# A change to a kernel

A Trainium2 kernel in raw Bass. Each change is traced through the code before it is run; then its result is given, and at the end why.

## The inputs

From the reference program:

~~~python
kernel_name = 'mk_adaln_d1_jaxref_r4_5d569c'
~~~

The reference program's inputs, by name, type and shape:

~~~text
L0_attn_x: float32 [4, 2048, 256]
L0_attn_head_dim_mask: int32 [128]
L0_attn_w_q: float32 [256, 128]
L0_attn_w_k: float32 [256, 128]
L0_attn_w_v: float32 [256, 128]
L0_attn_w_o: float32 [128, 256]
L0_ffn_shared_gate: float32 [512, 256]
L0_ffn_shared_up: float32 [512, 256]
L0_ffn_shared_down: float32 [256, 512]
L0_ffn_gate_w: float32 [8, 256, 512]
L0_ffn_up_w: float32 [8, 256, 512]
L0_ffn_down_w: float32 [8, 512, 256]
L0_ffn_router_w: float32 [8, 256]
L0_ffn_routing_bias: float32 [8]
L0_c: float32 [4, 256]
L0_wmod: float32 [256, 1536]
~~~

## The kernel

This version passes the check below. Parts that the changes do not touch are left out, as marked.

~~~python
from contextlib import ExitStack
import numpy as np
import concourse.bass as bass
from concourse import mybir
F32 = mybir.dt.float32
F32R = mybir.dt.float32r
BF16 = mybir.dt.bfloat16
I32 = mybir.dt.int32
U32 = mybir.dt.uint32
ALU = mybir.AluOpType
ACT = mybir.ActivationFunctionType
AX_X = mybir.AxisListType.X
P = 128
# ... lines 14 to 16 left out
def product(pe, out, l_hi, l_lo, r_hi, r_lo, first=True, last=True):
# ... lines 18 to 23 left out
def attention_phase(nc, d, x, cT_in, wmod, wqkv, wo, mask, router_w, router_bias):
    NB, S, H = x.shape
    D = P
    HC = H // P
    NT = S // P
    GQ = 256
    NG = S // GQ
    ALL = NB * NG
    SCALE = float(D) ** -0.5
    PAIR = 1024
    HALF = NT // 2
    RING = 3 * HALF
    QS = NG + 1
    with ExitStack() as ctx:
        sb = lambda n, s, t: ctx.enter_context(nc.sbuf_tensor(n, s, t))
        sem = lambda n: ctx.enter_context(nc.semaphore(n))
        s_pair = [ctx.enter_context(nc.psum_tensor(f"s_pair{i}", [P, PAIR], F32)) for i in range(2)]
        t_pair = ctx.enter_context(nc.psum_tensor("t_pair", [P, PAIR], F32))
        o_bank = ctx.enter_context(nc.psum_tensor("o_bank", [P, 512], F32))
        y_bank = ctx.enter_context(nc.psum_tensor("y_bank", [P, 512], F32))
        rows, ident = d.mod_rows, d.ident
        W = d.piece
        region = lambda n, s, t, o: nc.alloc_sbuf_tensor_at(n, s, t, offset=o)
        at = lambda k: d.z_at + 4 * S * k
        kT_hi, kT_lo = ([region(f"{n}{a}", [P, S], F32R, at(4 * a + k)) for a in range(2)]
                        for k, n in enumerate(("kT_hi", "kT_lo")))
        v_hi, v_lo = ([region(f"{n}{a}", [P, NT, D], F32R, at(4 * a + k + 2)) for a in range(2)]
                      for k, n in enumerate(("v_hi", "v_lo")))
        at = lambda k: d.w_shared_at + 4 * k
        XS = region("XS", [P, 3, 2, H], F32, at(0))
        w_hi, w_lo = (region(n, [P, HC, 3 * D], F32R, at(6 * H + 3 * D * HC * k)) for k, n in enumerate(("w_hi", "w_lo")))
        o = 6 * H + 6 * D * HC
        hT_hi, hT_lo = (region(n, [P, HC, GQ], F32R, at(o + HC * GQ * k)) for k, n in enumerate(("hT_hi", "hT_lo")))
# ... lines 57 to 90 stand in the diff
        negmax = sb("negmax", [P, 2], F32)
# ... lines 92 to 98 stand in the diff
        w_loaded, wo_loaded = sem("w_loaded"), sem("wo_loaded")
        x_in = [sem(f"x_in{i}") for i in range(3)]
# ... lines 101 to 103 left out
        mod_mm, mod_fix, row_fix, rows_moved = sem("mod_mm"), sem("mod_fix"), sem("row_fix"), sem("rows_moved")
        row_copied = sem("row_copied")
        wo_split = sem("wo_split")
# ... lines 107 to 111 left out
        s_mm, max_done, exp_done = sem("s_mm"), sem("max_done"), sem("exp_done")
# ... lines 113 to 115 left out
        y_mm, x1_done = sem("y_mm"), sem("x1_done")
# ... lines 117 to 142 left out
        def ring(G, k):
# ... lines 144 to 221 left out
            def normalise(m):
                pool.wait_ge(rstd_done, 2 * m + 2)
                for t in range(2):
                    pool.tensor_scalar(XS[:, m % 3, t, :], XS[:, m % 3, t, :], mv[:, m % 3, t, 0:1],
                                       rstd[:, m % 3, t:t + 1], ALU.subtract, ALU.mult).then_inc(xhat_done, 1)
# ... lines 227 to 291 left out
        def _(act):
# ... lines 293 to 342 left out
            def exps(G, c, h):
                t = 2 * G + c
                act.wait_ge(max_done, 4 * t + 4)
                act.activation(prob[:, c, PAIR * h:PAIR * h + PAIR], s_pair[h][:], ACT.Exp,
                               bias=negmax[:, c:c + 1], accum_out=esum[:, G % 2, c, h:h + 1]).then_inc(exp_done, 1)
            def high(G, c, h, i, n):
                act.wait_ge(t_mm, turned_at(G, c, h, i + n - 1))
                r = ring(G, HALF * h + 4 * i)
                act.activation(pT_hi[:, r:r + 4 * n, P * c:P * c + P],
                               t_pair[:, 512 * i:512 * (i + n)].rearrange("p (k q) -> p k q", q=P),
                               ACT.Copy).then_inc(t_hi, 1)
            def output_high(G):
                act.wait_ge(o_mm, G + 1)
                act.activation(oT_hi[:], o_bank[:, 0:GQ], ACT.Copy).then_inc(oT_hi_done, 1)
            def modulation_row(n):
                act.wait_ge(mod_mm, n + 2)
                act.activation(row_buf[:, n, :], o_bank[0:NB, :], ACT.Copy).then_inc(row_copied, 1)
            act.wait_ge(mod_mm, 1)
            act.wait_ge(w_split, 4)
            for G in range(ALL):
                m = G + NG
# ... lines 364 to 369 stand in the diff
                    modulation_row(0)
                if has_m(m):
# ... lines 372 to 387 left out
                    output_high(G - 1)
                high(G, 1, 0, 0, 1)
# ... lines 390 to 397 stand in the diff
                if m > NG:
                    pe.wait_ge(vq_lo_done, 2 * m)
                elif m >= 2:
                    pe.wait_ge(vt_done, 2 * m - 2)
                for t in range(2):
                    pe.wait_ge(xhat_done, 2 * m + t + 1)
                    for c in range(HC):
                        mm = pe.transpose(x_home(m)[:, GQ * c + P * t:GQ * c + P * t + P],
                                          XS[:, m % 3, t, P * c:P * c + P], ident[:])
                mm.then_inc(x_mm, 1)
            def project_rows(out, which, m):
                hi, lo = h_of(m)
                for c in range(HC):
                    mm = product(pe, out, w_hi[:, c, which * D:which * D + D], w_lo[:, c, which * D:which * D + D],
# ... lines 412 to 425 left out
            def turn_values(m):
                pe.wait_ge(v_copied, m - NG + 1)
                pe.wait_ge(vq_lo_done, 2 * m + 1)
                for t in range(2):
                    mm = pe.transpose(vq_home(m)[:, P * t:P * t + P], vt[:, m % 2, P * t:P * t + P], ident[:])
# ... lines 431 to 445 left out
            for w in range(2):
                for hc in range(HC):
                    for k in range(HC):
                        o = w * H + hc * P
                        mm = pe.matmul(o_bank[:, (w * HC + hc) * NB:(w * HC + hc + 1) * NB],
# ... lines 451 to 487 left out
            def turn(G, c, h):
                pe.wait_ge(exp_done, 4 * G + 2 * c + h + 1)
                for i in range(2):
                    if h == 1:
                        pe.wait_ge(t_lo, split_at(G, c, 0, i))
                    elif i == 0 and (G or c):
                        pe.wait_ge(t_lo, 6 * G + 3 * c)
                    for k in range(4):
                        o = PAIR * h + 512 * i + P * k
                        mm = pe.transpose(t_pair[:, 512 * i + P * k:512 * i + P * k + P], prob[:, c, o:o + P], ident[:])
                    mm.then_inc(t_mm, 1)
            def values(G, h):
# ... lines 500 to 507 left out
                for k in range(HALF * h, HALF * h + HALF):
                    mm = product(pe, o_bank[:, 0:GQ], v_hi[b % 2][:, k, :], v_lo[b % 2][:, k, :],
# ... lines 510 to 512 left out
            def project(G):
# ... lines 514 to 520 left out
                for c in range(2):
                    mm = product(pe, y_bank[:, H * c:H * c + H], oT_hi[:, P * c:P * c + P],
# ... lines 523 to 527 left out
            for G in range(ALL):
# ... lines 529 to 547 left out
                turn(G, 1, 0)
                if G + 1 < ALL:
                    scores(G + 1, 0, 0)
                if G >= 1:
                    project(G - 1)
# ... lines 553 to 562 stand in the diff
            def statistics(m):
                dve.wait_ge(x_in[m % 3], 16 * (m // 3 + 1))
# ... lines 565 to 569 left out
            def normalise(m):
                dve.wait_ge(rstd_done, 2 * m + 2)
                for t in range(2):
                    dve.tensor_scalar(XS[:, m % 3, t, :], XS[:, m % 3, t, :], mv[:, m % 3, t, 0:1],
                                      rstd[:, m % 3, t:t + 1], ALU.subtract, ALU.mult).then_inc(xhat_done, 1)
            def rows_low(m):
                dve.wait_ge(hT_hi_done, m + 1)
                hi, lo = h_of(m)
                dve.tensor_tensor(lo, vt[:, m % 2, :].rearrange("p (c q) -> p c q", c=HC), hi.bitcast(F32),
                                  ALU.subtract).then_inc(hT_lo_done, 1)
            def keys_low(m):
                dve.wait_ge(k_hi_done, m + 1)
                hi, lo = k_of(m)
                dve.tensor_tensor(lo, k_home(m), hi.bitcast(F32), ALU.subtract).then_inc(k_lo_done, 1)
# ... lines 584 to 658 left out
            def output_low(G):
                dve.wait_ge(oT_hi_done, G + 1)
                dve.tensor_tensor(oT_lo[:], o_bank[:, 0:GQ], oT_hi[:].bitcast(F32), ALU.subtract).then_inc(oT_lo_done, 1)
            def residual(G):
# ... lines 663 to 665 left out
                for c in range(2):
                    tile = XR[:, G % 3, c, :]
                    dve.scalar_tensor_tensor(out=tile, in0=y_bank[:, H * c:H * c + H],
                                             scalar=rden[:, G % 2, c:c + 1], in1=tile,
                                             op0=ALU.mult, op1=ALU.add).then_inc(x1_done, 1)
            def residual_statistics(G):
                for c in range(2):
                    dve.wait_ge(x1_done, 2 * G + c + 1)
                    dve.bn_stats(d.stats1[:, 2 * G + c, :], XR[:, G % 3, c, :]).then_inc(d.stats1_done, 1)
# ... lines 675 to 678 left out
            for G in range(ALL):
                m = G + NG
                if G == 4:
                    dve.wait_ge(d.router_split, 1)
                    dve.tensor_tensor(d.rw_both[:, :, d.E:2 * d.E], d.rw_raw[:], d.rw_both[:, :, 0:d.E].bitcast(F32),
                                      ALU.subtract).then_inc(d.router_split, 1)
# ... lines 685 to 688 left out
                    residual_statistics(G - 2)
                for b in range(NB - 1):
# ... lines 691 to 696 stand in the diff
                low(G, 0, 0, 1, 1)
                first_max(G, 1)
# ... lines 699 to 703 left out
                    values_low(m)
                if has_m(m + 3):
# ... lines 706 to 711 stand in the diff
                    first_max(G + 1, 0)
                if G >= 1:
# ... lines 714 to 724 stand in the diff
    pass
def inside(n, count):
    return not isinstance(n, int) or 0 <= n < count
def gated_blocks(ctx, nc, d, tag, count, H, I):
    HC, IC = H // P, I // P
    HALF_IC = IC // 2
    f = Namespace()
    sb = lambda n, s, t: ctx.enter_context(nc.sbuf_tensor(f"{tag}_{n}", s, t))
    sem = lambda n: ctx.enter_context(nc.semaphore(f"{tag}_{n}"))
# ... lines 734 to 753 stand in the diff
        return (aT_hi[:, at, :], aT_lo[:, at, :]) if at < 3 else (f.fourth[0][:], f.fourth[1][:])
    def up_home(k):
        return (u_bank, a_bank)[k % 2]
    def pe_turn_rows(pe, m, columns, rows, ready, value, free=None, taken=0):
# ... lines 758 to 760 left out
        elif inside(m - 1, count):
            pe.wait_ge(f.xT_lo_done, m)
        for c in range(columns):
            mm = pe.transpose(x_bank[:, P * c:P * c + P], rows(c), d.ident[:])
        mm.then_inc(f.xT_mm, 1)
    def pe_turn_two(pe, m, rows, ready, value):
        pe.wait_ge(ready, value)
        pe.wait_ge(f.xT_lo_done, m)
        for c in range(HC):
            for t in range(2):
                o = P * (2 * c + t)
                mm = pe.transpose(x_bank[:, o:o + P], rows(c, t), d.ident[:])
        mm.then_inc(f.xT_mm, 2)
    def pe_pair_gate_up(pe, m, k, weights, up_free, value, beside=iter(())):
# ... lines 775 to 777 left out
        flat = lambda t, c: t[:, k // 2 % 2, c, :, :].rearrange("p t n -> p (t n)")
        for out, hi, lo, done in ((g_bank, *weights[0], f.gate_mm), (up_home(k), *weights[1], f.up_mm)):
            if done is f.up_mm and inside(value - 1, count):
                pe.wait_ge(up_free, value)
            for i in range(HALF_IC):
                o = P * (HALF_IC * (k % 2) + i)
                for c in range(HC):
                    x_hi, x_lo = flat(xT_hi, c), flat(xT_lo, c)
                    w_hi, w_lo = hi(c)[:, o:o + P], lo(c)[:, o:o + P]
                    for n, (w, x) in enumerate(((w_hi, x_hi), (w_hi, x_lo), (w_lo, x_hi))):
                        mm = pe.matmul(out[:, 2 * P * i:2 * P * i + 2 * P], w, x, start=(c == 0 and n == 0),
                                       stop=(c == HC - 1 and n == 2))
                        if i == HALF_IC - 1 and c == HC - 1 and n == 2:
                            mm.then_inc(done, 1)
# ... lines 792 to 794 left out
    def pe_pair_down(pe, t, homes, weights, parts=(0, 1)):
        hi, lo = weights[2]
        for half in parts:
            a_hi, a_lo = aT_home(homes[half])
            for i in range(HALF_IC):
                c = HALF_IC * half + i
                o = 2 * P * i + P * t
                mm = product(pe, f.y_bank[t][:, 0:H], a_hi[:, o:o + P], a_lo[:, o:o + P],
                             hi(c), lo(c), c == 0, c == IC - 1)
# ... lines 804 to 812 stand in the diff
    def act_pair_products_high(act, m, at):
        act.wait_ge(f.prod_done, m + 1)
        act.activation(aT_home(at)[0], prod[:], ACT.Copy).then_inc(f.aT_hi_done, 1)
    def act_silu(act, m):
# ... lines 817 to 825 stand in the diff
                          ALU.subtract).then_inc(f.xT_lo_done, 2)
    def dve_pair_products_low(dve, m, at):
        dve.wait_ge(f.aT_hi_done, m + 1)
        dve.tensor_tensor(aT_home(at)[1], prod[:], aT_home(at)[0].bitcast(F32),
                          ALU.subtract).then_inc(f.aT_lo_done, 1)
    def dve_products(dve, m, up):
# ... lines 832 to 835 left out
        dve.tensor_tensor(prod[:], silu_g[:], up[:, 0:I], ALU.mult).then_inc(f.prod_done, 1)
# ... lines 837 to 839 left out
    f.act_both_high, f.act_two_high, f.act_silu = act_both_high, act_two_high, act_silu
    f.act_pair_products_high = act_pair_products_high
# ... lines 842 to 847 stand in the diff
    second = lambda k: d.stats1[:, tb, 3 * k + 2]
    gap, both, squares = d.mean_gap[:, tb], d.mean_sum[:, tb], d.squares[:, tb]
    dve.tensor_tensor(gap, mean(0), mean(1), ALU.subtract).then_inc(d.moments, 1)
    dve.tensor_tensor(both, mean(0), mean(1), ALU.add).then_inc(d.moments, 1)
    dve.tensor_tensor(squares, second(0), second(1), ALU.add).then_inc(d.moments, 1)
    dve.wait_ge(d.moments, 5 * b + 3)
    dve.scalar_tensor_tensor(out=gap, in0=gap, scalar=(d.row - 4) / 4.0, in1=gap,
                             op0=ALU.mult, op1=ALU.mult).then_inc(d.moments, 1)
    dve.wait_ge(d.moments, 5 * b + 4)
    dve.tensor_tensor(squares, squares, gap, ALU.add).then_inc(d.moments, 1)
def deviations(pool, d, b):
# ... lines 859 to 863 left out
    pool.tensor_tensor(d.rstd[:, tb], d.mean_gap[:, tb], d.minus_half[:], ALU.pow).then_inc(d.rstd_done, 1)
def offsets(dve, d, first, last):
    tb = slice(d.TB * first, d.TB * last + d.TB)
    dve.wait_ge(d.rstd_done, 2 * last + 2)
    dve.scalar_tensor_tensor(out=d.offset[:, tb], in0=d.mean_sum[:, tb], scalar=-0.5, in1=d.rstd[:, tb],
                             op0=ALU.mult, op1=ALU.mult).then_inc(d.offset_done, 1)
def keep_busy(pe, d, out, n):
    for _ in range(n):
        pe.matmul(out[:, 0:4 * P].rearrange("p (k n) -> p k n", k=4), d.before[:],
                  d.ones[:].unsqueeze(1).to_broadcast([P, 4, P]), start=True, stop=True)
def columns_of(parts, lo_at, o, n):
    return lambda c: parts[:, o + n * c:o + n * c + n], lambda c: parts[:, lo_at + o + n * c:lo_at + o + n * c + n]
def ffn_phase(nc, d, out):
    E, I, W, ROW = d.E, d.I, d.piece, d.row
    H = ROW - 4
    HC, IC = H // P, I // P
    NB, NT, TB = d.NB, d.NT, d.TB
    T = P * NT
    STEPS = d.steps
    ALL = STEPS + d.extra
# ... lines 884 to 887 left out
    GROUPS = len(d.groups)
    GS = STEPS // GROUPS
    RING = d.ring
# ... lines 891 to 896 left out
    for i in range(LATE):
# ... lines 898 to 903 left out
        first = len(chunk_order)
# ... lines 905 to 909 left out
    PIECE = I
    PIECES = 4 * W // PIECE
    Z, rows = d.Z, d.mod_rows
    with ExitStack() as ctx:
        sb = lambda n, s, t: ctx.enter_context(nc.sbuf_tensor(n, s, t))
        sem = lambda n: ctx.enter_context(nc.semaphore(n))
        f = gated_blocks(ctx, nc, d, "f", L0 + LATE, H, I)
        w_hi_done, w_lo_done = sem("w_hi_done"), sem("w_lo_done")
        x_bank, l_bank, r_bank = f.bank[3], f.bank[6], f.bank[7]
        rw_both, bias = d.rw_both, d.bias_col
        rw_hi = rw_both[:, :, 0:E]
        spare = d.spare
# ... lines 922 to 930 stand in the diff
        f.fourth = [nc.alloc_sbuf_tensor_at(n, [P, I], F32R, offset=more_at + 4 * (2 * H + I * k))
                    for k, n in enumerate(("aT_hi3", "aT_lo3"))]
        o = 2 * H + 2 * I
        late_norm = of_two(more[:, o:o + 2 * H])
        assert o + 2 * H <= SLOT
        h = more[:, SLOT:SLOT + 4 * ROW].rearrange("p (s t h) -> p s t h", s=2, t=2)
        o = SLOT + 4 * ROW
        y, late_vt = (of_two(more[:, o + 2 * H * k:o + 2 * H * k + 2 * H]) for k in range(2))
        assert o + 4 * H <= 2 * SLOT
        rstd, offset = d.rstd, d.offset
# ... lines 941 to 950 left out
        slot = rest
        best1, code1, best2, code2, total, gap, place2 = (
            sb(n, [P, GS, 2], F32) for n in ("best1", "code1", "best2", "code2", "total", "gap", "place2"))
        base = sb("base", [P, GROUPS + 1, E], F32)
# ... lines 955 to 962 left out
        behind = h_rows[PLAN_GROUP % RING].rearrange("p s t h -> p (s t h)")[:, 0:B * E].rearrange(
# ... lines 964 to 967 left out
        expert_of = sb("expert_of", [1, B + 1], F32)
        packed = sb("packed", [1, PACKS], F32)
# ... lines 970 to 976 stand in the diff
        logit_done, prob_done = sem("logit_done"), sem("prob_done")
        route, rank_mm, placed = sem("route"), sem("rank_mm"), sem("placed")
        sent = [sem(f"sent{i}") for i in range(RING)]
# ... lines 980 to 997 left out
        def at(j):
# ... lines 999 to 1007 left out
        def experts(eng, j):
            at_pack = at(j // 2 if isinstance(j, int) else half(j, 0))
            packed = eng.value_load(d.table[0:1, 1, at_pack], min_val=0, max_val=E ** 4 - 1)
            return [(packed >> (LOG_E * k)) & (E - 1) for k in range(4)]
        def raw_half(e, n):
            parts = d.w_all[:, ds(e & 1, 1) if not isinstance(e, int) else slice(e, e + 1), 0:2 * W].bitcast(F32)
            return parts.rearrange("p o (a n) -> p (o a) n", n=I)[:, :, I // 2 * n:I // 2 * n + I // 2]
        def of_half(t, n):
# ... lines 1016 to 1026 stand in the diff
            return STEPS + s if s < d.extra else L0 + s - d.extra
        def single_norm(s):
# ... lines 1029 to 1036 left out
        def _(sp):
            sp.dma_start(rows[:, :, 0:H], d.mod_d.rearrange("o (b n) -> o b n", b=NB)[:, :, 3 * H:4 * H]
                         .to_broadcast([P, NB, H])).then_inc(gate_loaded, 16)
            for j in range(2):
                for k in range(HC):
                    src = d.mod_d.rearrange("o (b j c p) -> p (o j) c b", b=NB, j=4, c=HC)[:, j + 1, k, :]
                    sp.dma_start(d.mod_cols[:, j, k, :], src, allow_slow_non_contiguous=True).then_inc(gate_loaded, 16)
# ... lines 1044 to 1051 left out
            def load_weights(e, k, n):
                o = n * k
                part, at_w = (o // W) % 2, o % W
# ... lines 1055 to 1059 left out
            for e in range(E):
                row = sp.value_load(free_i[0:1, e:e + 1], min_val=0, max_val=d.all_rows - 2 * P)
# ... lines 1062 to 1101 left out
        def _(pool):
# ... lines 1103 to 1118 left out
            def load(j, par):
                row = pool.value_load(d.table[0:1, 0, at(j)], min_val=0, max_val=d.all_rows - 2 * P)
# ... lines 1121 to 1146 left out
        def _(act):
            def normalise(m):
                if m % TB == 0:
                    act.wait_ge(offset_done, m // TB + 1)
                    for k in (m // TB, m // TB + NB // 2):
                        act.wait_ge(x_loaded[k], 16)
# ... lines 1153 to 1162 stand in the diff
                n = STEPS + s
                act.activation(single_norm(s), Z[:, d.home(n), :], ACT.Identity, scale=rstd[:, n:n + 1],
                               bias=offset[:, n:n + 1]).then_inc(single_done, 1)
            def single_high(s):
                m = step_of(s)
                b = (STEPS + s) // TB
                act.wait_ge(f.xT_mm, m + 1)
                if s == 0:
                    act.wait_ge(gate_loaded, 80)
                if s >= 2:
                    act.wait_ge(f.xT_lo_done, step_of(s - 2) + 1)
                for c in range(HC):
                    act.activation(single_vt(s)[:, P * c:P * c + P], x_bank[:, P * c:P * c + P], ACT.Identity,
                                   scale=d.mod_cols[:, 1, c, b:b + 1], bias=d.mod_cols[:, 0, c, b:b + 1]
                                   ).then_inc(vt_done, 1)
                act.wait_ge(vt_done, HC * s + HC)
                act.activation(f.pair_rows(f.xT_hi, m), single_vt(s).rearrange("p (c t) -> p c t", t=P),
                               ACT.Copy).then_inc(f.xT_hi_done, 1)
            def split_high(j, n, e):
                if isinstance(e, int):
                    act.wait_ge(sent[1], ONCE * (GROUPS // RING))
                    act.wait_ge(d.w_ready, 64)
                else:
# ... lines 1186 to 1196 stand in the diff
                elif n + 3 < ALL:
                    normalise_single(n + 3 - STEPS)
                if n >= 1:
                    f.act_pair_products_high(act, n - 1, home(n - 1))
                if n + 2 < STEPS:
                    act.wait_ge(logit_mm, n // 2 + 1)
                    f.act_both_high(act, n + 2, n + 2)
# ... lines 1204 to 1210 left out
                if n < STEPS and n % 2 == 0:
# ... lines 1212 to 1214 left out
                    act.activation(logits_T[:], l_bank[0:2 * E, :], ACT.Identity, bias=bias[:]).then_inc(logit_copied, 1)
# ... lines 1216 to 1267 left out
        def _(pe):
            def router(n):
                def small(part, c, low):
# ... lines 1271 to 1275 left out
                    mm = pe.matmul(l_bank[0:2 * E, o:o + 2 * P], rw_both[:, c, :], x, start=(c == 0), stop=(c == HC - 1))
# ... lines 1277 to 1281 left out
            def turn_logits(n):
                pe.wait_ge(logit_copied, n // 2 + 1)
                for i in range(2):
                    for part in range(2):
                        o = 2 * P * part + P * i
                        k = 2 * E * (2 * i + part)
                        mm = pe.transpose(l_bank[:, k:k + 2 * E], logits_T[:, o:o + P], d.ident[0:2 * E, 0:2 * E])
                mm.then_inc(logit_turned, 1)
            def ranks(g):
# ... lines 1291 to 1294 left out
                pe.matmul(r_bank[:, 0:wide], d.before[:], picks, start=True, stop=False)
                for s in range(1, 2 * size):
                    pe.matmul(r_bank[:, E * s:wide], d.ones[:], picks[:, 0:wide - E * s], start=False,
                              stop=s == 2 * size - 1)
                for t in range(2 * size):
                    mm = pe.matmul(r_bank[:, wide:wide + E], d.ones[:], picks[:, E * t:E * t + E],
                                   start=(t == 0), stop=(t == 2 * size - 1))
# ... lines 1302 to 1308 stand in the diff
                    s = tile_of(m) - STEPS
                    after_single = s not in (0, d.extra)
                    f.pe_turn_rows(pe, m, HC, lambda c: single_norm(s)[:, P * c:P * c + P], single_done, s + 1,
                                   vt_done if after_single else None, HC * s)
# ... lines 1313 to 1330 left out
            def down_pair(m):
                pe.wait_ge(f.aT_lo_done, m + 2)
# ... lines 1333 to 1346 stand in the diff
                if n % 2 and n >= 3:
                    down_pair(n - 3)
                if n % GS == 1 and 1 <= n // GS <= GROUPS:
                    ranks(n // GS - 1)
                routed = n < STEPS and n % 2 == 0
# ... lines 1352 to 1357 stand in the diff
            whole = lambda parts, g: lambda c: parts[:, HC * g + c, :]
            current = [(whole(d.w_cur_hi, g), whole(d.w_cur_lo, g)) for g in range(2)]
# ... lines 1360 to 1388 left out
            for k in range(2):
                pe.wait_ge(f.aT_lo_done, last + k + 1)
                for t in range(2):
                    if k == 0:
                        bank_free(last + t)
                    f.pe_pair_down(pe, t, (home(last), home(last + 1)), shared_weights, (k,))
# ... lines 1395 to 1407 stand in the diff
                dve.tensor_tensor(f.pair_rows(f.xT_lo, m), single_vt(s).rearrange("p (c t) -> p c t", t=P),
                                  f.pair_rows(f.xT_hi, m).bitcast(F32), ALU.subtract).then_inc(f.xT_lo_done, 1)
            def add_logits(n):
                dve.wait_ge(logit_turned, n // 2 + 1)
                parts = l_bank[:, 0:8 * E].rearrange("p (q k e) -> p q e k", k=2, e=E)
                pair = logits[:, n % GS:n % GS + 2, :, :].rearrange("p t s e -> p (t s) e")
                dve.tensor_reduce(pair, parts, AX_X, ALU.add).then_inc(logit_done, 1)
            def gated(m):
# ... lines 1416 to 1418 left out
                dve.tensor_tensor(gys[m >= L0][:, m % 2, :], f.y_bank[m % 2][:, 0:H], rows[:, tile_of(m) // TB, 0:H],
                                  ALU.mult).then_inc(f.y_out, 1)
            def shared_out(m):
                dve.wait_ge(f.y_out, shared_count(m))
                z = Z[:, d.home(tile_of(m)), :]
                dve.tensor_tensor(z, gys[m >= L0][:, m % 2, :], z, ALU.add).then_inc(gy_done, 1)
# ... lines 1425 to 1456 left out
            def scores(g):
                first, size = d.groups[g]
# ... lines 1459 to 1546 left out
            def split_low(j, n, e):
                dve.wait_ge(w_hi_done, 2 * j + n + 1)
                dve.tensor_tensor(of_half(d.w_cur_lo, n), raw_half(e, n), of_half(d.w_cur_hi, n).bitcast(F32),
                                  ALU.subtract).then_inc(w_lo_done, 1)
            def gate_chunk(k):
# ... lines 1552 to 1556 left out
                dve.tensor_tensor(slots[:, k % SLOTS], slots[:, k % SLOTS], gate, ALU.mult).then_inc(gated_done, 1)
            def output_chunk(k):
# ... lines 1559 to 1562 left out
                dve.tensor_tensor(own, own, slots[:, k % SLOTS], ALU.add).then_inc(out_done, 1)
            def add_late(i):
                k = chunk_order.index((ALL + i) // C)
                m = L0 + i
                dve.wait_ge(f.y_mm, m + 1)
                dve.wait_ge(y_sum[k % SLOTS], 16 * (k // SLOTS + 1))
# ... lines 1569 to 1582 stand in the diff
                    offsets(dve, d, NB - 1, NB - 1)
                if n + 3 < STEPS:
                    scale(n + 3)
                if n >= 3:
                    gated(n - 3)
                if n + 3 < STEPS:
                    shift(n + 3)
# ... lines 1590 to 1620 left out
            def step(j, par):
                if par == 0:
                    who[:] = experts(dve, j)
                first = isinstance(j, int) and j == 0
# ... lines 1625 to 1676 left out
    d.ident = sb("ident", [P, P], F32)
    d.minus_half = sb("minus_half", [P, 16], F32)
    d.before = sb("before", [P, P], BF16)
# ... lines 1680 to 1704 left out
        H = d.row - 4
# ... lines 1706 to 1719 left out
def layer(nc, x, mask, cT_in, wmod, wqkv, wo, shared_gate, shared_up, shared_down, router_w, router_bias,
          gate_w, up_w, down_w, out):
    d = Namespace()
    NB, S, H = x.shape
# ... lines 1724 to 1726 left out
    d.NB, d.NT, d.E = NB, T // P, E
# ... lines 1728 to 1733 left out
    I = shared_gate.shape[2]
    d.piece = H * I // P
    d.row = H + 4
    d.TB = S // P
    d.early = NB // 2
    d.steps = T // P // 2
    d.extra = 10
    d.ring = 4
    chunk = 4
    d.groups = [(n, chunk) for n in range(0, d.steps, chunk)]
# ... lines 1744 to 1752 left out
    with ExitStack() as ctx:
        sb = lambda n, s, t: ctx.enter_context(nc.sbuf_tensor(n, s, t))
        sem = lambda n: ctx.enter_context(nc.semaphore(n))
        d.mod_rows = sb("mod_rows", [P, NB, 3 * H], F32)
        d.stats1 = sb("stats1", [P, T // P, 6], F32)
        d.mean_gap, d.mean_sum, d.squares, d.rstd, d.offset = (
            sb(n, [P, T // P], F32) for n in ("mean_gap", "mean_sum", "squares", "rstd1", "offset1"))
# ... lines 1760 to 1766 left out
        d.x_loaded = [sem(f"x_loaded{b}") for b in range(NB)]
# ... lines 1768 to 1770 left out
        d.router_loaded, d.router_split, d.offset_done = sem("router_loaded"), sem("router_split"), sem("offset_done")
# ... lines 1772 to 1776 left out
        d.Z = nc.alloc_sbuf_tensor_at("Z", [P, T // P, H], F32, offset=d.z_at)
        d.w_shared = nc.alloc_sbuf_tensor_at("w_shared", [P, 6 * d.piece], F32R, offset=d.w_shared_at)
        d.first_half = (0, NB // 2)
        batches = [b + NB // 2 * k for b in range(NB // 2) for k in range(2)]
        d.home = lambda n: d.TB * batches.index(n // d.TB) + n % d.TB
        def load_rows(sp, b):
            t = d.home(d.TB * b)
# ... lines 1784 to 1798 stand in the diff
        d.pad = sb("pad", [P, d.row], F32)
        d.block_rows = sb("block_rows", [P, d.pairs, 2], F32)
        d.table = sb("table", [1, 2, d.blocks], I32)
        d.ends_i = sb("ends_i", [1, E], I32)
        d.I = I
        ffn_phase(nc, d, out.rearrange("b (p t) h -> b p t h", p=P))
def kernel(**inputs):
# ... lines 1806 to 1809 left out
    H = a["wmod"].shape[0]
    E, _, I = a["ffn_gate_w"].shape
# ... lines 1812 to 1838 left out
~~~

## The check

Each version is built for the chip and then run in the instruction-level simulator with its race detector on. The run must end, and the outputs must be finite and agree with the reference within bounds. A version can fail by a data race, a semaphore race, a deadlock, NaN or inf, wrong values, a read of memory that it has not written, or a refusal by the build. The simulator fills memory that was never written with NaN and refuses most reads of bytes that still belong to an earlier tile.

## Change 1, to the kernel above

~~~diff
--- before.py
+++ after.py
@@ -57,34 +57,31 @@
         vt = region("vt", [P, 2, 512], F32, at(o + 2 * HC * GQ))
         piece_hi = region("piece_hi", [P, W], F32R, at(o + 2 * HC * GQ + 1024))
         assert o + 2 * HC * GQ + 1024 + W <= 6 * W
-        XR = sb("XR", [P, 3, 2, H], F32)
+        prob = sb("prob", [P, 2, S], F32)
+        flat = prob[:, :, :].rearrange("p a s -> p (a s)")
+        assert nc.sbuf_base == d.h0_at
         wo_masked = sb("wo_masked", [P, H], F32)
         wo_gated = sb("wo_gated", [P, H], F32)
+        sign = sb("sign", [NB, H], F32)
+        piece_raw = sb("piece_raw", [P, W], F32)
         wo_hi = sb("wo_hi", [P, 2, H], F32R)
         wo_lo = sb("wo_lo", [P, 2, H], F32R)
+        assert nc.sbuf_base >= d.h0_at + 8 * (d.steps // len(d.groups)) * d.row
+        XR = sb("XR", [P, 3, 2, H], F32)
         mask_i = sb("mask_i", [P, 1], I32)
         mask_f = sb("mask_f", [P, 1], F32)
         cT = sb("cT", [P, HC, NB], F32)
         ce = sb("ce", [P, HC, NB], F32)
-        sign = sb("sign", [NB, H], F32)
         mod_cols = sb("mod_cols", [P, 2, HC, NB], F32)
         stats = sb("stats", [P, 3, 2, 6], F32)
         mv = sb("mv", [P, 3, 2, 2], F32)
         veps = sb("veps", [P, 3, 2], F32)
         rstd = sb("rstd", [P, 3, 2], F32)
-        qT_hi = sb("qT_hi", [P, QS, GQ], F32R)
-        qT_lo = sb("qT_lo", [P, QS, GQ], F32R)
-        prob = sb("prob", [P, 2, S], F32)
-        flat = prob[:, :, :].rearrange("p a s -> p (a s)")
         wmod_rows = region("wmod_rows", [P, 2, HC, 512], F32, d.z_at + 4 * S * 5)
         wmod_sb = flat[:, 0:HC * 6 * H].rearrange("p (k n) -> p k n", k=HC)
         w_raw = flat[:, HC * 6 * H:HC * (6 * H + 3 * D)].rearrange("p (k n) -> p k n", k=HC)
         wo_raw = flat[:, HC * (6 * H + 3 * D):HC * (6 * H + 3 * D) + H]
         row_buf = XR[0:NB, :, :, :].rearrange("p a t h -> p (a t h)")[:, 0:4 * H].rearrange("p (k n) -> p k n", k=2)
-        pT_hi = sb("pT_hi", [P, RING, GQ], F32R)
-        pT_lo = sb("pT_lo", [P, RING, GQ], F32R)
-        early_hi = pT_hi[:, 0:NT, :].rearrange("p (m c) q -> p m c q", c=HC)
-        early_lo = pT_lo[:, 0:NT, :].rearrange("p (m c) q -> p m c q", c=HC)
         oT_hi = sb("oT_hi", [P, GQ], F32R)
         oT_lo = sb("oT_lo", [P, GQ], F32R)
         bmax = sb("bmax", [P, 2, 3], F32)
@@ -92,7 +89,14 @@
         esum = sb("esum", [P, 2, 2, 2], F32)
         den = sb("den", [P, 2, 2], F32)
         rden = sb("rden", [P, 2, 2], F32)
-        piece_raw = sb("piece_raw", [P, W], F32)
+        pT_hi = sb("pT_hi", [P, RING, GQ], F32R)
+        pT_lo = sb("pT_lo", [P, RING, GQ], F32R)
+        early_hi = pT_hi[:, 0:NT, :].rearrange("p (m c) q -> p m c q", c=HC)
+        early_lo = pT_lo[:, 0:NT, :].rearrange("p (m c) q -> p m c q", c=HC)
+        assert nc.sbuf_base <= d.xT_at
+        qT_hi = sb("qT_hi", [P, QS, GQ], F32R)
+        qT_lo = sb("qT_lo", [P, QS, GQ], F32R)
+        assert nc.sbuf_base >= d.xT_at + 48 * H
         PIECES = len(d.matrices)
         piece_in, piece_split, piece_out = sem("piece_in"), sem("piece_split"), sem("piece_out")
         c_loaded, cols_loaded, rows_loaded = sem("c_loaded"), sem("cols_loaded"), sem("rows_loaded")
@@ -364,6 +368,12 @@
                 if G == 2:
                     act.wait_ge(d.router_loaded, 32)
                     act.activation(d.rw_both[:, :, 0:d.E], d.rw_raw[:], ACT.Copy).then_inc(d.router_split, 1)
+                if G == ALL - 1:
+                    act.wait_ge(wo_split, 3 * NB)
+                    act.wait_ge(piece_out, 32 * PIECES)
+                    act.wait_ge(d.offset_done, 1)
+                    for b in d.first_half:
+                        act.wait_ge(d.x_loaded[b], 16)
                 exps(G, 0, 0)
                 exps(G, 0, 1)
                 if G == 0:
@@ -390,8 +400,14 @@
                 high(G, 1, 0, 1, 1)
                 if has_m(m + 1):
                     rows_high(m + 1)
+                if G == ALL - 1:
+                    for m in range(2):
+                        normalise_rows(act, d, m)
                 high(G, 1, 1, 0, 2)
+            next_rows = s_pair[1][:, 512:1024]
+            both_high(act, d, next_rows, 0, 0)
             output_high(ALL - 1)
+            both_high(act, d, next_rows, 1, 1)
         @block.tensor
         def _(pe):
             def turn_rows(m):
@@ -553,10 +569,15 @@
                 turn(G, 1, 1)
                 if G + 1 < ALL:
                     scores(G + 1, 0, 1)
+            next_rows = s_pair[1][:, 512:1024]
+            pe.wait_ge(exp_done, 4 * ALL)
+            turn_rows_of(pe, d, next_rows, 0)
             values(ALL - 1, 0)
             values(ALL - 1, 1)
+            pe.wait_ge(d.xT_lo_done, 1)
+            turn_rows_of(pe, d, next_rows, 1)
             project(ALL - 1)
-            keep_busy(pe, d, s_pair[0], 4)
+            keep_busy(pe, d, s_pair[0], 7)
             pe.wait_ge(x1_done, 2 * ALL)
         @block.vector
         def _(dve):
@@ -691,6 +712,8 @@
                     if G == NG * (b + 1) + 2:
                         dve.wait_ge(d.stats1_done, 2 * NG * (b + 1))
                         join_statistics(dve, d, b)
+                if G == NG * (NB - 1) + 4:
+                    offsets(dve, d, 0, NB - 2)
                 if has_m(m):
                     keys_low(m)
                 low(G, 0, 0, 0, 1)
@@ -706,6 +729,8 @@
                     statistics(m + 3)
                 if G >= 1:
                     output_low(G - 1)
+                if G == ALL - 1:
+                    dve.wait_ge(rows_moved, 32)
                 low(G, 1, 0, 0, 1)
                 low(G, 1, 0, 1, 1)
                 if G + 1 < ALL:
@@ -714,11 +739,16 @@
                     residual(G - 1)
                 if G + 1 < ALL:
                     second_max(G + 1, 0)
+            scale_rows(dve, d, 0)
+            shift_rows(dve, d, 0)
             low(ALL - 1, 1, 1, 0, 2)
+            both_low(dve, d, s_pair[1][:, 512:1024], 0, 0)
+            scale_rows(dve, d, 1)
+            shift_rows(dve, d, 1)
             denominators(ALL - 1)
+            output_low(ALL - 1)
+            both_low(dve, d, s_pair[1][:, 512:1024], 1, 1)
             residual_statistics(ALL - 2)
-            offsets(dve, d, 0, NB - 2)
-            output_low(ALL - 1)
             residual(ALL - 1)
             residual_statistics(ALL - 1)
 class Namespace:
@@ -734,20 +764,21 @@
     f.bank = [ctx.enter_context(nc.psum_tensor(f"{tag}_bank{i}", [P, 512], F32)) for i in range(8)]
     g_bank, u_bank, a_bank, x_bank = f.bank[0:4]
     f.y_bank = f.bank[4:6]
-    xT_hi, xT_lo = sb("xT_hi", [P, 3, HC, 2, P], F32R), sb("xT_lo", [P, 3, HC, 2, P], F32R)
+    xT_hi, xT_lo = d.xT_hi, d.xT_lo
     f.xT_hi, f.xT_lo = xT_hi, xT_lo
     silu_g, prod = sb("silu_g", [P, I], F32), sb("prod", [P, I], F32)
     aT_hi, aT_lo = sb("aT_hi", [P, 3, I], F32R), sb("aT_lo", [P, 3, I], F32R)
-    f.xT_mm, f.xT_hi_done, f.xT_lo_done = sem("xT_mm"), sem("xT_hi_done"), sem("xT_lo_done")
+    gap = d.xT_at - nc.sbuf_base
+    assert gap >= 0
+    sb("gap", [P, gap // 4], F32)
+    sb("xT_room", [P, 12 * H], F32)
+    f.xT_mm, f.xT_hi_done, f.xT_lo_done = d.xT_mm, d.xT_hi_done, d.xT_lo_done
     f.gate_mm, f.up_mm, f.silu_done, f.prod_done = sem("gate_mm"), sem("up_mm"), sem("silu_done"), sem("prod_done")
     f.aT_mm, f.aT_hi_done, f.aT_lo_done = sem("aT_mm"), sem("aT_hi_done"), sem("aT_lo_done")
     f.y_mm, f.y_out = sem("y_mm"), sem("y_out")
     of_two = x_bank[:, 0:2 * HC * P].rearrange("p (c t n) -> p c t n", c=HC, t=2)
     def pair_rows(t, k):
         return t[:, k // 2 % 2, :, k % 2, :]
-    def both_rows(t, k):
-        first = k // 2 % 2
-        return t[:, first:3:2 - first, :, k % 2, :]
     def two_rows(t, slot):
         return t[:, slot, :, :, :]
     def aT_home(at):
@@ -804,9 +835,7 @@
         if parts[-1] == 1:
             mm.then_inc(f.y_mm, 1)
     def act_both_high(act, m, k):
-        act.wait_ge(f.xT_mm, m + 1)
-        act.activation(both_rows(xT_hi, k), x_bank[:, 0:2 * HC * P].rearrange("p (s c t) -> p s c t", s=2, c=HC),
-                       ACT.Copy).then_inc(f.xT_hi_done, 1)
+        both_high(act, d, x_bank, m, k)
     def act_two_high(act, m, slot):
         act.wait_ge(f.xT_mm, m + 2)
         act.activation(two_rows(xT_hi, slot), of_two, ACT.Copy).then_inc(f.xT_hi_done, 2)
@@ -817,9 +846,7 @@
         act.wait_ge(f.gate_mm, m + 1)
         act.activation(silu_g[:], g_bank[:, 0:I], ACT.Silu).then_inc(f.silu_done, 1)
     def dve_both_low(dve, m, k):
-        dve.wait_ge(f.xT_hi_done, m + 1)
-        dve.tensor_tensor(both_rows(xT_lo, k), x_bank[:, 0:2 * HC * P].rearrange("p (s c t) -> p s c t", s=2, c=HC),
-                          both_rows(xT_hi, k).bitcast(F32), ALU.subtract).then_inc(f.xT_lo_done, 1)
+        both_low(dve, d, x_bank, m, k)
     def dve_two_low(dve, m, slot):
         dve.wait_ge(f.xT_hi_done, m + 2)
         dve.tensor_tensor(two_rows(xT_lo, slot), of_two, two_rows(xT_hi, slot).bitcast(F32),
@@ -842,6 +869,41 @@
     f.dve_both_low, f.dve_two_low, f.dve_products = dve_both_low, dve_two_low, dve_products
     f.dve_pair_products_low = dve_pair_products_low
     return f
+def rows_at(d, m):
+    return d.h_rows[m // d.GS % d.ring][:, :, m % d.GS, 0:d.row - 4]
+def both_halves(d, m, k):
+    H = d.row - 4
+    b = m // d.TB
+    return d.mod_rows[:, b:b + d.NB // 2 + 1:d.NB // 2, k * H:k * H + H]
+def both_rows(t, k):
+    first = k // 2 % 2
+    return t[:, first:3:2 - first, :, k % 2, :]
+def normalise_rows(act, d, m):
+    for part in range(2):
+        n = m + d.steps * part
+        act.activation(rows_at(d, m)[:, part, :], d.Z[:, d.home(n), :], ACT.Identity, scale=d.rstd[:, n:n + 1],
+                       bias=d.offset[:, n:n + 1]).then_inc(d.norm_done, 1)
+def scale_rows(dve, d, m):
+    dve.wait_ge(d.norm_done, 2 * m + 2)
+    dve.tensor_tensor(rows_at(d, m), rows_at(d, m), both_halves(d, m, 2), ALU.mult).then_inc(d.scaled_done, 1)
+def shift_rows(dve, d, m):
+    dve.wait_ge(d.scaled_done, m + 1)
+    dve.tensor_tensor(rows_at(d, m), rows_at(d, m), both_halves(d, m, 1), ALU.add).then_inc(d.rows_ready, 1)
+def turn_rows_of(pe, d, bank, m):
+    HC = (d.row - 4) // P
+    pe.wait_ge(d.rows_ready, m + 1)
+    for c in range(2 * HC):
+        mm = pe.transpose(bank[:, P * c:P * c + P], rows_at(d, m)[:, c // HC, P * (c % HC):P * (c % HC) + P], d.ident[:])
+    mm.then_inc(d.xT_mm, 1)
+def turned_both(bank):
+    return bank[:, 0:4 * P].rearrange("p (s c t) -> p s c t", s=2, c=2)
+def both_high(act, d, bank, m, k):
+    act.wait_ge(d.xT_mm, m + 1)
+    act.activation(both_rows(d.xT_hi, k), turned_both(bank), ACT.Copy).then_inc(d.xT_hi_done, 1)
+def both_low(dve, d, bank, m, k):
+    dve.wait_ge(d.xT_hi_done, m + 1)
+    dve.tensor_tensor(both_rows(d.xT_lo, k), turned_both(bank), both_rows(d.xT_hi, k).bitcast(F32),
+                      ALU.subtract).then_inc(d.xT_lo_done, 1)
 def join_statistics(dve, d, b):
     tb = slice(d.TB * b, d.TB * b + d.TB)
     mean = lambda k: d.stats1[:, tb, 3 * k + 1]
@@ -922,9 +984,9 @@
         SLOT = 2 * GS * ROW
         in_slot = lambda ap: ap.rearrange("p (s t h) -> p s t h", s=2, t=GS)
         of_two = lambda ap: ap.rearrange("p (a n) -> p a n", a=2)
-        more = sb("more_rows", [P, 2 * SLOT], F32)
-        more_at = nc.sbuf_base - 8 * SLOT
-        h_rows = [in_slot(part[:, o:o + SLOT]) for part, o in ((spare, 0), (spare, 4 * W), (more, 0), (more, SLOT))]
+        more, more_at = d.more, d.more_at
+        h_rows = d.h_rows = [d.h_rows[0]] + [in_slot(part[:, o:o + SLOT])
+                                             for part, o in ((spare, 4 * W), (more, 0), (more, SLOT))]
         early_norm, early_vt, early_gys = (of_two(spare[:, SLOT + 2 * H * k:SLOT + 2 * H * k + 2 * H]) for k in range(3))
         assert SLOT + 6 * H <= 4 * W
         gys = [early_gys, of_two(more[:, 0:2 * H])]
@@ -970,7 +1032,7 @@
         free_i = sb("free_i", [1, E], I32)
         x_loaded, gate_loaded = d.x_loaded, sem("s_gate_loaded")
         router_split, offset_done = d.router_split, d.offset_done
-        norm_done, scaled_done, rows_ready = sem("norm_done"), sem("scaled_done"), sem("rows_ready")
+        norm_done, scaled_done, rows_ready = d.norm_done, d.scaled_done, d.rows_ready
         single_done, vt_done = sem("single_done"), sem("f_vt_done")
         gy_done = sem("gy_done")
         logit_mm, logit_copied, logit_turned = sem("logit_mm"), sem("logit_copied"), sem("logit_turned")
@@ -1016,11 +1078,6 @@
             return t[:, :, I // 2 * n:I // 2 * n + I // 2]
         def place_of(j, par, n):
             return ALL + 2 * j + n, ALL + 2 * par + n
-        def both_halves(m, o):
-            b = m // TB
-            return rows[:, b:b + NB // 2 + 1:NB // 2, o:o + H]
-        def rows_at(m):
-            return h_rows[m // GS % RING][:, :, m % GS, 0:H]
         def home(m):
             return m % 3 if m < ALL else (0, 3, 1, 2)[(m - ALL) % 4]
         def step_of(s):
@@ -1153,10 +1210,7 @@
                 g = m // GS
                 if m % GS == 0 and g >= RING:
                     act.wait_ge(sent[g % RING], ONCE * (g // RING))
-                for part in range(2):
-                    n = m + STEPS * part
-                    act.activation(rows_at(m)[:, part, :], Z[:, d.home(n), :], ACT.Identity, scale=rstd[:, n:n + 1],
-                                   bias=offset[:, n:n + 1]).then_inc(norm_done, 1)
+                normalise_rows(act, d, m)
             def normalise_single(s):
                 if s >= 2:
                     act.wait_ge(f.xT_mm, step_of(s - 2) + 1)
@@ -1186,11 +1240,7 @@
                     act.wait_ge(f.up_mm, 2 * j + (ALL + n - 1))
                     act.wait_ge(d.w_ready, 16 * PIECES * e + 64)
                 act.activation(of_half(d.w_cur_hi, n), raw_half(e, n), ACT.Copy).then_inc(w_hi_done, 1)
-            normalise(0)
-            normalise(1)
-            f.act_both_high(act, 0, 0)
             normalise(2)
-            f.act_both_high(act, 1, 1)
             for n in range(ALL):
                 if n + 3 < STEPS:
                     normalise(n + 3)
@@ -1302,7 +1352,7 @@
                 mm.then_inc(rank_mm, 1)
             def turn(m):
                 if m < STEPS:
-                    ap = rows_at(m)
+                    ap = rows_at(d, m)
                     f.pe_turn_rows(pe, m, 2 * HC, lambda c: ap[:, c // HC, P * (c % HC):P * (c % HC) + P],
                                    rows_ready, m + 1)
                 else:
@@ -1333,14 +1383,10 @@
                 for t in range(2):
                     bank_free(m + t)
                     f.pe_pair_down(pe, t, (home(m), home(m + 1)), shared_weights)
-            keep_busy(pe, d, r_bank, 10)
-            turn(0)
-            keep_busy(pe, d, r_bank, 4)
-            turn(1)
             pe.wait_ge(router_split, 2)
             pe.wait_ge(d.shared_ready, 16)
             for n in range(ALL):
-                if n + 2 < ALL:
+                if 0 < n < ALL - 2:
                     turn(n + 2)
                 elif n + 1 == ALL:
                     turn_two(0, 0)
@@ -1352,6 +1398,8 @@
                 if routed and n:
                     pe.wait_ge(logit_done, n // 2)
                 f.pe_pair_gate_up(pe, n, n, shared_weights, f.prod_done, n - 1, router(n) if routed else iter(()))
+                if n == 0:
+                    turn(2)
                 if routed:
                     turn_logits(n)
             pe.wait_ge(plan, PLAN)
@@ -1395,13 +1443,9 @@
         @block.vector
         def _(dve):
             def scale(m):
-                dve.wait_ge(norm_done, 2 * m + 2)
-                dve.tensor_tensor(rows_at(m), rows_at(m), both_halves(m, 2 * H),
-                                  ALU.mult).then_inc(scaled_done, 1)
+                scale_rows(dve, d, m)
             def shift(m):
-                dve.wait_ge(scaled_done, m + 1)
-                dve.tensor_tensor(rows_at(m), rows_at(m), both_halves(m, H),
-                                  ALU.add).then_inc(rows_ready, 1)
+                shift_rows(dve, d, m)
             def single_low(s):
                 m = step_of(s)
                 dve.wait_ge(f.xT_hi_done, m + 1)
@@ -1569,14 +1613,8 @@
                 part = slots[:, k % SLOTS, (ALL + i) % C, :]
                 dve.tensor_tensor(part, f.y_bank[m % 2][:, 0:H], part, ALU.add).then_inc(f.y_out, 1)
             dve.tensor_copy(base[:, 0, :], d.first_row[:, 0:E]).then_inc(d.base_set, 1)
-            scale(0)
-            shift(0)
-            scale(1)
-            shift(1)
-            f.dve_both_low(dve, 0, 0)
             scale(2)
             shift(2)
-            f.dve_both_low(dve, 1, 1)
             join_statistics(dve, d, NB - 1)
             for n in range(ALL):
                 if n == 2:
@@ -1784,15 +1822,29 @@
             sp.dma_start(d.Z[:, t:t + d.TB, :], d.x1[S * b:S * b + S, :].rearrange("(p t) h -> p t h", p=P)
                          ).then_inc(d.x_loaded[b], 16)
         d.load_rows = load_rows
+        base = nc.sbuf_base
+        d.GS = d.steps // len(d.groups)
+        slot = 2 * d.GS * d.row
+        d.h0_at = base + 16 * d.piece
+        d.xT_at = base + 87040
+        h0 = nc.alloc_sbuf_tensor_at("h0_rows", [P, slot], F32, offset=d.h0_at)
+        d.h_rows = [h0[:, 0:slot].rearrange("p (s t h) -> p s t h", s=2, t=d.GS)]
+        d.xT_hi, d.xT_lo = (nc.alloc_sbuf_tensor_at(n, [P, 3, H // P, 2, P], F32R, offset=d.xT_at + 24 * H * k)
+                            for k, n in enumerate(("xT_hi", "xT_lo")))
+        d.norm_done, d.scaled_done, d.rows_ready = sem("norm_done"), sem("scaled_done"), sem("rows_ready")
+        d.xT_mm, d.xT_hi_done, d.xT_lo_done = sem("xT_mm"), sem("xT_hi_done"), sem("xT_lo_done")
         attention_phase(nc, d, x, cT_in, wmod, wqkv, wo, mask, router_w, router_bias)
-        d.mod_cols = sb("mod_cols1", [P, 2, H // P, NB], F32)
         W = d.piece
         sb("w_block", [P, 12 * W], F32)
         at = nc.sbuf_base - 48 * W
+        assert at == base
         d.w_all = nc.alloc_sbuf_tensor_at("w_all", [P, 2, 4 * W], F32R, offset=at)
         d.w_cur_hi, d.w_cur_lo = (nc.alloc_sbuf_tensor_at(n, [P, 2 * H // P, I], F32R, offset=at + 8 * W * k)
                                   for k, n in ((4, "w_cur_hi"), (5, "w_cur_lo")))
         d.spare = nc.alloc_sbuf_tensor_at("spare_rows", [P, 8 * W], F32, offset=at + 16 * W)
+        d.mod_cols = sb("mod_cols1", [P, 2, H // P, NB], F32)
+        d.more = sb("more_rows", [P, 2 * slot], F32)
+        d.more_at = nc.sbuf_base - 8 * slot
         d.consts.numbers = sb("numbers", [P, d.blocks], F32)
         d.consts.own_rows = sb("own_rows", [P, d.pairs, 2], F32)
         d.tokens = sb("tokens", [P, d.NT], F32)
~~~

### Trace

1. The hunks, in order.
- Attention layout: `prob` first, then `wo_masked`, `wo_gated`, `sign`, `piece_raw`, `wo_hi`, `wo_lo` from the start of the future h0 rows on; XR follows; pT before qT; qT over the future xT; asserts.
- ACT, G == ALL-1: new waits, `normalise_rows` for m 0 and 1, then `both_high` around `output_high`.
- PE: two turns into `s_pair[1][:, 512:1024]`, `keep_busy` 4 to 7.
- DVE: `offsets` moves to G == NG*(NB-1)+4, a `rows_moved` wait, and the scale, shift and low work for rows 0 and 1.
- `gated_blocks`: shared xT tensors and semaphores, `gap`, `xT_room`. Helpers become global.
- `ffn_phase`: first steps removed, `turn(2)` moved, `more` from `d`.
- `layer`: fixed addresses and outer semaphores.

2. Sizes. y_bank holds two H slices, so H = 256 and HC = 2; `prob` takes 1024*h for two halves, so S = 2048. I = 512 gives piece W = 1024. The printed slices fit NB = 4: steps 32, attention ALL = 32, NG = 8, TB = 16, GS = 4, row 260.

3. Does h0 line up? `prob` takes 8*2048 = 16384 bytes, and `h0_at` is base + 16*1024 = 16384. `spare` starts at at + 16W with `assert at == base`, so h_rows[0] is the spare's slot 0. The attention pieces after it are 1024+1024+1024+4096+2048+2048 = 11264, and the slot is 8320. The assert holds.

4. Does h0 destroy live `wo_hi`? `wo_hi` starts at relative 7168, and project(31) still reads it. Rows are 1040 bytes: m = 0 writes 0..1024 and 4160..5184; m = 1 writes 1040..2064 and 5200..6224. All lie below 7168. Rows 2 and 3 reach 8320, but they are written only in `ffn_phase`. The touched owners are `wo_masked`, `wo_gated`, `sign` and `piece_raw`.

5. Are those owners finished? ACT waits `wo_split, 3 * NB`, `piece_out, 32 * PIECES`, `offset_done, 1` and `x_loaded` 16 for b = 0 and 2. The first two names match the last uses of the wo staging and of `piece_raw`. `sign` belongs to the early modulation. The code incrementing `wo_split` and `piece_out` is left out; nothing printed contradicts the counts.

6. Does xT overlay live data? xT_hi and xT_lo are 6144 bytes each: 87040..99328. Before qT: 16384+11264+6144 = 33792; pT 49152; oT 2048; the printed small tensors a few hundred bytes. That is about 85.5 KB before bmax neighbours and padding, below 87040. qT adds 18432, ending near 104 KB, above 99328. Thus pT stays clear and only qT is overlaid. The last qT reads are PE's scores(31,1,*). The PE turn waits `exp_done, 4 * ALL` = 128, and ACT's xT write waits `xT_mm` 1. That closes qT.

7. PSUM. `s_pair[1][:, 512:1024]` is one bank, four 128-column transposes. Its last readers are the maxima (`max_done` precedes the exp) and exp number 128; PE waits 128. Turn 1 waits `xT_lo_done, 1`, which follows `xT_hi_done` 1, so both readers of turn 0 are done. `keep_busy` writes `s_pair[0]` columns 0..512, also behind 128. DVE reads the bank only after ACT's increment, so no collision.

8. Tail deadlock? ACT: high(31,1,0,*), four normalisations (norm_done 4), high(31,1,1,0,2), both_high 0, output_high, both_high 1. DVE: low(31,1,0,*), residual(30), scale and shift 0, low(31,1,1), both_low 0, scale and shift 1, denominators, output_low, both_low 1. PE: turn(31,1,1), turn rows 0 (rows_ready 1), values, turn rows 1 (xT_lo_done 1, rows_ready 2), project(31). values(31,1) needs low(31,1,1), which needs ACT's high, itself dependent only on turn(31,1,1). output_high needs values, already behind turn rows 0. No cycle.

9. Could the new early waits block? At G = 28 DVE waits `rstd_done` 6; batch 2 is joined at G = 26, two iterations earlier, and pool's `deviations` call is left out. ACT at G = 31 waits for the Z load of batch 2 and for the pieces. Z homes 0..31 fill 32768 bytes, exactly the a = 0 K/V set; batch 3 uses a = 1, so the load can run then. SP's order is in left-out lines; a load issued behind the G = 31 store would hang. No printed line says so.

10. `rows_moved, 32` protects DVE's reads of `mod_rows` columns H..3H. The two DMAs' statements are left out. ffn's load overwrites only columns 0..H, so columns H..3H keep their attention values.

11. DVE in-place chain: scale waits norm_done 2 then 4, shift waits scaled_done 1 then 2. The Trainium skill says the DRAIN does not make a same-engine read-after-write safe; the wait supplies it. `both_halves` slices b:b+3:2, batches 0 and 2.

12. FFN counts continue: after attention norm_done 4, rows_ready 2, xT_mm, xT_hi_done and xT_lo_done 2. `normalise(2)` skips `m % TB == 0`; the lost waits on offset_done and x_loaded were taken by ACT at G = 31. turn(2) waits rows_ready 3 and xT_lo_done 2, and gives xT_mm 3. Both come before or at the start of the loop.

13. Moving turn(2) after gate_up(0): ACT at n = 0 does normalise(3), waits `logit_mm` 1 (raised beside gate_up 0), then xT_mm 3. PE needs neither an ACT product for gate_up(0) nor `logit_copied` before turn(2); turn_logits(0) follows it. At n = 1 the loop turns 3, up to n = ALL-3 turning ALL-1. Each turn occurs once.

14. Space after attention: 49152 + 64 + 16640 + silu/prod 4096 + aT 12288 = 82240, leaving 4800 before 87040 for pad 1040, numbers, own_rows, block_rows, table, tokens and so on. With a block count near 72 these need roughly 3 KB, so `gap >= 0` is plausible. The whole total cannot be formed from the printed lines; growth is only the gap. `xT_room` 12*256*4 = 12288 covers both xT tensors.

15. Weighing. No printed step shows a fault. The riskiest access is ACT's xT write over qT, closed by `pe.wait_ge(exp_done, 4 * ALL)` before the turn and by `xT_mm`. Next is the h0 write over `piece_raw`, closed by `act.wait_ge(piece_out, 32 * PIECES)`. The residual doubt is a hang from unseen SP or pool order, or a layout assert. The forecast is a pass.

Verdict before the run: it passes the check (chance of passing: 75 in 100).

### Result

The version failed with a data race.

~~~text
RaceCondition: Single-core race (core 0)
WRITE(spare_rows_8969) without proper synchronization with prior op READ(XR) that updates x1_out2 to 160, but this WRITE only waited on x1_out2 >= 144. The prior op is SDMA packets on HWDGE queue of SP (qSPDynamicHW) engines 0,1,2,3,4,5,6,7,8,9,10,11,12,13,14,15 (#133 on engine 0).
Prior Instruction I-355 :  SP DMACopy wait:S[x1_done]>=60 out=[dt.float32@x1_set+1575424:[[4096, 128], [1, 512]]] in=[dt.float32@XR_set+1024:[[1536, 128], [1, 512]]] queue=qSPDynamicHW mode=Copy oob_is_err=True cce_op=AluOpType.bypass single_packet=False ant_dge_precooked=True  update:S[x1_out2]+=16
Current Instruction I-10226 : ACT Activation out=[dt.float32@spare_rows_8969_set+4096:[[8192, 128], [1, 256]]] in=[dt.float32@Z_49_set+1024:[[16384, 128], [1, 256]], dt.float32@offset1_set+4:[[64, 128], [1, 1]], dt.float32@rstd1_set+4:[[64, 128], [1, 1]], 0] func=ActivationFunctionType.Identity  update:S[norm_done]++1
~~~

## Trying a fix

The prior op is SP's store of residual group 29: `x1_done>=60` is 2*29+2, and `XR_set+1024` is slot 29 % 3 = 2. It raises `x1_out2` to 160; the write is ordered only after 144. The write is `normalise(4)`: element 4096 of `spare_rows` is `h_rows[1]`. The change moved `XR = sb("XR", ...)` to relative bytes 27648..33792, slot 2 from 31744. Row 4 writes 32768..33792. Step 4 checked only h0, not the rest of `spare`. `early_gys`, 28800..30848, likewise lies over slots 0 and 1, stored by groups 30 and 31. A repair must order these writes after the last stores. Batch 3's load reads what they wrote, so `x_loaded[NB - 1]` likely proves them complete. The ACT wait before row 4 also precedes `gated(0)` through the products and `down_pair(0)`.

~~~diff
--- before.py
+++ after.py
@@ -1209,4 +1209,6 @@
                         act.wait_ge(x_loaded[k], 16)
                 g = m // GS
+                if m == GS:
+                    act.wait_ge(x_loaded[NB - 1], 16)
                 if m % GS == 0 and g >= RING:
                     act.wait_ge(sent[g % RING], ONCE * (g // RING))
~~~

The wait makes row 4 follow the load of batch 3, and that load must follow the stores of groups 29, 30 and 31. The first `early_gys` write follows through PE and DVE. No layout or count changes. The new risk is a hang if SP issues that load, in lines left out, behind work that needs ACT past step 1; `normalise(16)` already needs it later. Another race hidden by this one may show. A pass is more likely. Chance of passing: 73 in 100.

The patched version passed the check.

The run confirms that the added wait closes the race and does not hang; it was not run on a chip. That the load of batch 3 follows the stores rests on left-out lines; for group 29's store the pass bears it out. "A repair must order these writes" is too strong: moving XR clear of them would also serve. `early_vt`, 26752..28800, reaches into slot 0 too, and the try did not list it. Row 4's range in the try is its first part alone; the second part, 36928..37952, lies past XR. The wait covers more than the stores: rows 4 to 15 no longer overlap batch 3's load, which row 16 awaited already.

## Why change 1 failed

The deciding rule, from the message and the Trainium skill's DMA page, is that the full completion count, or something ordered after it, shows a DMA is done, and a smaller count does not. Before the change XR came first, at 0..6144 from the base, clear of every row ACT wrote, so none of those rows had to wait for its stores. A late store would send wrong x1 rows on a chip; whether it is ever that late is not run.

The trace in hindsight. Steps 3 to 5 fell short. Step 3 checked where the spare begins, and step 4 treated "The touched owners are `wo_masked`, `wo_gated`, `sign` and `piece_raw`" as the list. The rest of the moved layout was not followed under `spare_rows`. Step 6 already had 33792 as the end of XR; setting it beside `(spare, 4 * W)` shows the overlap, and XR's last readers include DMA stores, which PE's `x1_done` wait does not cover. The sentence "No printed step shows a fault" in step 15 is therefore false.

Step 4 also dismissed rows 2 and 3 as "written only in `ffn_phase`". Row 2's second part is 6240..7264 from the start of h0, over `wo_hi` from 7168, and `normalise(2)` has no printed wait for `project(ALL - 1)`; ACT's last `xT_mm` wait, for 2, is met before it. Row 3's second part, 7280..8304, also crosses into the second half of `wo_hi`, from 8192, and `normalise(3)` has no printed wait for that product either. Which half `project(ALL - 1)` reads is in left-out lines. Any ordering there must come from the end of the block, which the printed code does not settle. The patched version leaves these bytes as they were, and its run reports no race on them.

To carry over. When scratch tensors are moved under a later phase's region, list every byte range the later phase writes against every earlier owner. For each owner, find what orders the new write after the owner's last use. Where that use is a DMA, look for a wait on the DMA's full completion count, or a wait on something ordered after it; a smaller count does not show it.
